# A change to a kernel

A Trainium2 kernel in raw Bass. Each change is traced through the code before it is run; then its result is given, and at the end why.

## The inputs

From the reference program:

~~~python
kernel_name = 'mk_conv_preact_d4_conv_nhwc128_e787d1'
~~~

The reference program's inputs, by name, type and shape:

~~~text
x: float32 [2, 128, 128, 128]
L0_conv_Wq: float32 [128, 128]
L0_conv_bq: float32 [128]
L0_conv_Wk: float32 [128, 128]
L0_conv_bk: float32 [128]
L0_conv_Wv: float32 [128, 128]
L0_conv_bv: float32 [128]
L0_conv_Wp: float32 [128, 128]
L0_conv_bp: float32 [128]
L0_conv_bias_table: float32 [2209, 4]
L1_conv_w1: float32 [128, 128, 16, 2]
L1_conv_w2: float32 [128, 128, 16, 2]
L1_conv_ff_w0: float32 [128, 512]
L1_conv_ff_b0: float32 [512]
L1_conv_ff_w1: float32 [512, 128]
L1_conv_ff_b1: float32 [128]
L1_conv_ln_g: float32 [128]
L1_conv_ln_b: float32 [128]
L2_conv_Wf: float32 [128, 128]
L2_conv_bf: float32 [128]
L2_conv_Wi: float32 [128, 128]
L2_conv_bi: float32 [128]
L2_conv_Wd: float32 [128, 128]
L2_conv_bd: float32 [128]
L2_conv_A_real: float32 [64, 7, 7]
L2_conv_A_imag: float32 [64, 7, 7]
L2_conv_B_real: float32 [64, 7, 7]
L2_conv_B_imag: float32 [64, 7, 7]
L3_conv_W_in: float32 [512, 128]
L3_conv_conv_w: float32 [256, 1, 3, 3]
L3_conv_conv_b: float32 [256]
L3_conv_x_proj_w: float32 [4, 40, 256]
L3_conv_dt_proj_w: float32 [4, 256, 8]
L3_conv_dt_proj_b: float32 [4, 256]
L3_conv_A_logs: float32 [1024, 16]
L3_conv_Ds: float32 [1024]
L3_conv_ln_w: float32 [256]
L3_conv_ln_b: float32 [256]
L3_conv_W_out: float32 [128, 256]
~~~

## The kernel

This version passes the check below. Parts that the changes do not touch are left out, as marked.

~~~python
from contextlib import ExitStack
import numpy as np
import concourse.bass as bass
from concourse import mybir
F32 = mybir.dt.float32
BF16 = mybir.dt.bfloat16
ALU = mybir.AluOpType
ACT = mybir.ActivationFunctionType
AXX = mybir.AxisListType.X
B, HW, C = 2, 128, 128
L = HW * HW
EPS = 1e-5
class Lane:
    def __init__(self, sem):
        self.sem, self.items, self.first = sem, [], []
        self.linked = False
    def do(self, fn, *args, after=(), **kw):
        if self.linked and self.items:
            after = [*after, (self, len(self.items) - 1)]
        self.items.append([fn, args, kw, [*self.first, *after], False])
        self.first = []
        return (self, len(self.items) - 1)
    def number(self):
        self.count, n = [], 0
        for it in self.items:
            n += it[4]
            self.count.append(n)
    def play(self, eng):
        seen = {}
        for fn, args, kw, after, marked in self.items:
# ... lines 31 to 35 left out
            for src, v in need.items():
                if v > seen.get(src, 0):
                    eng.wait_ge(src.sem, v)
# ... lines 39 to 47 left out
class Ring:
    def __init__(self, bufs):
        self.bufs, self.n = bufs, 0
        self.held = [[] for _ in bufs]
    def take(self):
        i = self.n % len(self.bufs)
        self.n += 1
        w, self.held[i] = self.held[i], []
        return i, self.bufs[i], w
class Core:
    def __init__(self, nc, ctx):
        self.nc, self.ctx = nc, ctx
        self.lanes = {}
        for n in ("pe", "act", "dve", "pool", "sp"):
            self.lanes[n] = Lane(ctx.enter_context(nc.semaphore(f"s_{n}")))
        self.chans = []
        self.words = 51600
        self.mem = ctx.enter_context(nc.sbuf_tensor("mem", [128, self.words], F32))
        self.ps = ctx.enter_context(nc.psum_tensor("ps", [128, 8, 512], F32))
        self.low = self.top = 0
        self.nchan = 0
    def chan(self):
        self.nchan += 1
        c = Chan(self.ctx.enter_context(self.nc.semaphore(f"d{self.nchan}")))
        self.chans.append(c)
        return c
    def buf(self, *shape, dt=F32, parts=128):
        n = int(np.prod(shape))
        words = n if dt == F32 else (n + 1) // 2
        assert self.top + words <= self.words, (self.top, words)
        a = self.mem[0:parts, self.top:self.top + words]
        self.top += words
        if dt != F32:
            a = a.bitcast(dt)
        if len(shape) == 2:
            a = a.rearrange("p (a b) -> p a b", a=shape[0])
        elif len(shape) == 3:
            a = a.rearrange("p (a b c) -> p a b c", a=shape[0], b=shape[1])
        return a
    def dma(self, chan, out, in_, after=(), lane="sp"):
        ln = self.lanes[lane]
        eng = {"sp": self.nc.sync, "pool": self.nc.gpsimd, "act": self.nc.scalar}[lane]
        chan.n += 16
        ln.do(lambda o=out, i=in_, s=chan.sem, e=eng: e.dma_start(o, i).then_inc(s, 16), after=after)
        return (chan, chan.n)
# ... lines 93 to 96 left out
        for ln in self.lanes.values():
# ... lines 98 to 100 left out
        for ln in self.lanes.values():
# ... lines 102 to 107 left out
        for ln in self.lanes.values():
# ... lines 109 to 126 left out
    nc, V, S, T = k.nc, k.lanes["dve"], k.lanes["act"], k.lanes["pe"]
    mv, sm = d["mv"], d["sm"]
# ... lines 129 to 141 left out
    t = V.do(nc.vector.scalar_tensor_tensor, out=d["nb"], in0=sm[:, 0:2], scalar=-1.0, in1=d["rs"],
             op0=ALU.mult, op1=ALU.mult, after=[t])
    return t
def first_stats(k, d, xin):
    nc, V = k.nc, k.lanes["dve"]
    ring = Ring([k.buf(4096) for _ in range(4)])
# ... lines 148 to 158 left out
def layer0(k, d, I, xin, xout):
    nc = k.nc
    V, S, T = k.lanes["dve"], k.lanes["act"], k.lanes["pe"]
    ps = k.ps
# ... lines 163 to 171 left out
    scale = 32 ** -0.5
# ... lines 173 to 178 left out
    xnr = Ring([k.buf(9, 8, 16) for _ in range(2)])
    chr_ = [k.chan() for _ in range(NO)]
    held = [[] for _ in range(NO)]
# ... lines 182 to 185 left out
    outr = Ring([k.buf(16, 128) for _ in range(2)])
# ... lines 187 to 199 left out
        w, held[i] = held[i], []
# ... lines 201 to 205 left out
        j, xn, w = xnr.take()
# ... lines 207 to 209 left out
        rs, nb = d["rs"][:, b:b + 1], d["nb"][:, b:b + 1]
        ts = []
# ... lines 212 to 253 left out
        xnr.held[j] = [t for t in tk]
# ... lines 255 to 257 left out
    st = {}
# ... lines 259 to 275 left out
        qi, qt = octs[b, 2 * wi + 1 + t]
# ... lines 277 to 281 left out
        j, tl, w = Tr.take()
# ... lines 283 to 287 left out
        Sp.held[i] = [tm]
        tn = V.do(nc.vector.tensor_scalar, mxc[:, 1:2], mxc[:, 0:1], -1.0, None, ALU.mult, after=[tm])
        st[n] = {"tn": tn, "T": (j, tl), "m": mxc}
# ... lines 291 to 297 left out
        j, tl = u["T"]
        pi, p, w = Pr.take()
# ... lines 300 to 302 left out
        Tr.held[j] = [te]
# ... lines 304 to 306 left out
        pi, p = u["P"]
        i, q, w = PTp.take()
        j, pt, w2 = PTr.take()
# ... lines 310 to 314 left out
        t2 = S.do(nc.scalar.copy, pt[:, 512:1024], q[:, 512:1024], after=[tt, *w2])
        Pr.held[pi] = [tt]
        PTp.held[i] = [t1, t2]
# ... lines 318 to 325 left out
        m, o_, w = wn["O"]
# ... lines 327 to 331 left out
        PTr.held[j] = [tt]
# ... lines 333 to 351 left out
        m, o_, oi, ob, t2 = wn["fin"]
        tt = T.do(nc.tensor.transpose, o_[:, 128:256], ob, d["ident"], after=[t2])
        Osb.held[oi] = [tt]
# ... lines 355 to 357 left out
        t3 = S.do(nc.scalar.activation, ot[:, 128 * t:128 * t + 128], o_[:, 128:256], ACT.Identity,
                  bias=bv4[:, 2:3], after=[tt, *w])
        misc.held[m] = [t3]
# ... lines 361 to 383 left out
    N = len(units) // B
# ... lines 385 to 390 left out
def layer1(k, d, I, xin, xout):
    nc = k.nc
    V, S, T, G_ = k.lanes["dve"], k.lanes["act"], k.lanes["pe"], k.lanes["pool"]
    ps = k.ps
    stats = d["stats2"]
    xn = k.buf(128, 128)
# ... lines 397 to 400 left out
    XT = Ring([k.buf(4, 128) for _ in range(2)])
# ... lines 402 to 408 left out
    t_c = k.dma(c0, idft, I["idft"])
# ... lines 410 to 421 left out
    sqr = Ring([over(512) for _ in range(2)])
    sdr = Ring([over(512) for _ in range(2)])
    yr = Ring([over(512) for _ in range(2)])
    xr = Ring([over(512) for _ in range(4)])
    outr = Ring([over(512) for _ in range(3)])
    cx = [k.chan() for _ in range(4)]
    cin = [k.chan() for _ in range(4)]
    cxr = [k.chan() for _ in range(4)]
    co = [k.chan() for _ in range(3)]
# ... lines 431 to 436 left out
    for b in range(B):
        rs, nb = d["rs"][:, b:b + 1], d["nb"][:, b:b + 1]
        tx = []
# ... lines 440 to 448 left out
        for dr in range(2):
# ... lines 450 to 467 left out
            for g in range(32):
# ... lines 469 to 472 left out
                    tt = T.do(nc.tensor.transpose, p[:, j * 128:(j + 1) * 128], src, d["ident"],
                              after=[*w, *(tx if dr else tx[0:2 * (g // 8) + 2])])
                xi, xt, w2 = XT.take()
# ... lines 476 to 483 left out
            for ky in range(16):
                i, p, w = Gp.take()
                o_ = p[:, 0:256]
# ... lines 487 to 499 left out
            def inverse(g, gi, gt, t_ev):
# ... lines 501 to 507 left out
                else:
                    o_ = hs[:, :, 4 * g:4 * g + 4]
# ... lines 510 to 515 left out
            for g in range(32):
# ... lines 517 to 521 left out
                gi, gt, w2 = gT.take()
# ... lines 523 to 531 left out
        h1p, h2p, mp = Ring(bank[0:3]), Ring(bank[3:5]), Ring(bank[5:8])
# ... lines 533 to 553 left out
        def f2(n):
# ... lines 555 to 560 left out
            j, h2, w2 = h2r.take()
# ... lines 562 to 564 left out
        def f3(n):
            j, h2, ev = u[n]["h2"]
            i, p, w = mp.take()
            tt = T.do(nc.tensor.matmul, p, d["avg"], h2, start=True, stop=True, after=[*w, ev])
            di, dd, w2 = ddr.take()
            t1 = V.do(nc.vector.tensor_tensor, dd, h2, p, ALU.subtract, after=[tt, ev, *w2])
            mp.held[i] = [t1]
            h2r.held[j] = [t1]
            qi, sq, w3 = sqr.take()
# ... lines 574 to 576 left out
        def f4(n):
            qi, sq, t2 = u[n]["sq"]
            i, p, w = mp.take()
            tt = T.do(nc.tensor.matmul, p, d["avg"], sq, start=True, stop=True, after=[*w, t2])
            sqr.held[qi] = [tt]
            si, sd, w2 = sdr.take()
            t1 = V.do(nc.vector.tensor_scalar, sd, p, EPS, None, ALU.add, after=[tt, *w2])
# ... lines 584 to 586 left out
        def f5(n):
            si, sd, t2 = u[n]["sd"]
            di, dd, t1 = u[n]["dd"]
            yi, y, w = yr.take()
            t3 = V.do(nc.vector.reciprocal, sd, sd, after=[t2])
            t4 = V.do(nc.vector.tensor_tensor, y, dd, sd, ALU.mult, after=[t3, *w])
            sdr.held[si] = [t4]
            ddr.held[di] = [t4]
            t5 = V.do(nc.vector.tensor_scalar, y, y, sm[:, 5:6], sm[:, 6:7], ALU.mult, ALU.add, after=[t4])
            xi, x, tl = u[n]["x"]
            oi, o_, w = outr.take()
            t6 = G_.do(nc.gpsimd.tensor_tensor, o_, y, x, ALU.add, after=[t5, tl, *w])
            yr.held[yi] = [t6]
            xr.held[xi] = [t6]
            t7 = V.do(nc.vector.bn_stats, stats[:, b, n * 6:n * 6 + 6], o_, after=[t6])
            ds = k.dma(co[oi], xout[:, b, n * 512:(n + 1) * 512], o_, after=[t6])
# ... lines 603 to 611 left out
def layer2(k, d, I, xin, xout):
    nc = k.nc
    V, S, T, P = k.lanes["dve"], k.lanes["act"], k.lanes["pe"], k.lanes["pool"]
    stats = d["stats2"]
    N = 512
# ... lines 617 to 628 left out
    V.linked = P.linked = True
# ... lines 630 to 640 left out
    for _ in range(2):
# ... lines 642 to 654 left out
    def load(n):
# ... lines 656 to 659 left out
        t1 = k.dma(c[1], s["xc"], xin[:, :, sl], after=fr)
# ... lines 661 to 663 left out
        for b in range(B):
            for h in range(2):
                t3 = k.dma(c[3], s["res"][64 * b:64 * b + 64, h, :], xin[64 * h:64 * h + 64, b, sl], after=fr)
        loads[n] = (t0, t1, t2, t3)
    load(0)
    for n in range(NC):
# ... lines 670 to 672 left out
        for ln in (V, S, T, P):
            ln.first = ln.first + list(fr)
        sp = {}
        for i, (nm, w) in enumerate((("Ar", kern[:, 0, :]), ("Ai", nk[:, 0, :]), ("Br", kern[:, 1, :]),
                                     ("Bi", nk[:, 1, :]))):
# ... lines 678 to 680 left out
        for b in range(B):
            t["xc"] = S.do(nc.scalar.activation, s["xc"][:, b, :], s["xc"][:, b, :], ACT.Identity,
                           bias=d["nb"][:, b:b + 1], scale=d["rs"][:, b:b + 1], after=[t_xc])
# ... lines 684 to 689 left out
        for gi, gn in enumerate(("f", "g", "e")):
            for h in range(2):
# ... lines 692 to 701 left out
                else:
                    ev = S.do(nc.scalar.activation, s[gn][:, h, :], p, ACT.Sigmoid,
                              bias=bg[:, 2 * gi + h:2 * gi + h + 1], after=[tt, t_bg])
# ... lines 705 to 709 left out
        for h in range(2):
            t["xp"] = S.do(nc.scalar.activation, s["xp"][:, h, :], s["xp"][:, h, :], ACT.Identity,
                           bias=pk[:, 2 * h + 1:2 * h + 2], scale=pk[:, 2 * h:2 * h + 1], after=[t_xp, t_pk])
# ... lines 713 to 716 left out
        for h, nm in enumerate(("Ar", "Ai")):
            t["A"] = V.do(nc.vector.tensor_tensor, s["A"][:, h, :], s["u3"], sp[nm][1], ALU.mult, after=[t["u3"]])
# ... lines 719 to 748 left out
        P.do(nc.gpsimd.tensor_tensor, s["w2"][:, 0, :], s["p12"], ii, ALU.mult)
        t["w2"] = P.do(nc.gpsimd.tensor_tensor, s["w2"][:, 1, :], s["m22"], ii, ALU.mult)
        P.do(nc.gpsimd.tensor_tensor, s["w2"][:, 0, :], s["e"][:, 0, :], s["w2"][:, 0, :], ALU.subtract,
             after=[t["w2"]])
        t["Mv"] = P.do(nc.gpsimd.tensor_tensor, s["w2"][:, 1, :], s["e"][:, 1, :], s["w2"][:, 1, :], ALU.add)
# ... lines 754 to 756 left out
        v("b1", "u3", ALU.subtract, "u2", "u3", "u2")
# ... lines 758 to 774 left out
        v("b2", "u2", ALU.subtract, "b2", "b2", "u2")
        v("u1", "a2", ALU.mult, "u3", "a2", "u3")
        v("u2", "a2", ALU.mult, "m2", "a2", "m2")
        v("u2", "b2", ALU.subtract, "u2", "u2", "b2")
# ... lines 779 to 786 left out
        v("b2", "b2", ALU.subtract, "u3", "b2", "u3")
        al = s["u4"].unsqueeze(1).broadcast_to([128, 2, N])
        be = s["b2"].unsqueeze(1).broadcast_to([128, 2, N])
        t["r1"] = V.do(nc.vector.tensor_tensor, s["w2"], s["w2"], al, ALU.mult, after=[t["Mv"], t["u4"]])
        t["r2"] = P.do(nc.gpsimd.tensor_tensor, s["sp"], s["sp"], be, ALU.mult, after=[t["b2"], t["Mv"]])
        if n + 1 < NC:
            load(n + 1)
        t["r3"] = P.do(nc.gpsimd.tensor_tensor, s["w2"], s["w2"], s["sp"], ALU.add, after=[t["r1"], t["r2"]])
        oi, o_, w = outs.take()
        t["o"] = P.do(nc.gpsimd.tensor_tensor, o_, s["w2"], s["res"], ALU.add, after=[t["r3"], tr, *w])
        for h in range(2):
            t["st"] = V.do(nc.vector.bn_stats, d["statp"][:, h, n * 6:n * 6 + 6], o_[:, h, :], after=[t["o"]])
        for b in range(B):
            for h in range(2):
                td = k.dma(couts[oi], xout[64 * h:64 * h + 64, b, n * N:(n + 1) * N],
                           o_[64 * b:64 * b + 64, h, :], after=[t["o"]])
        outs.held[oi] = [t["st"], td]
        done[n % 2] = [t["st"], t["o"], t["xp"], tt]
    V.linked = P.linked = False
    mvp = k.buf(2, 2)
    for h in range(2):
        ta = V.do(nc.vector.bn_aggr, mvp[:, h, :], d["statp"][:, h, :], after=[t["st"]])
    for b in range(B):
        for h in range(2):
            tt = T.do(nc.tensor.matmul, bank[4][64 * h:64 * h + 64, 2 * b:2 * b + 2],
                      d["ident"][:, 64 * b:64 * b + 64], mvp[:, h, :], start=True, stop=True,
                      after=[ta, *pr.held[0]])
    return V.do(nc.vector.tensor_copy, d["mv"].rearrange("p a b -> p (a b)"), bank[4][:, 0:4], after=[tt])
def layer3(k, d, I, xin, xout):
    nc = k.nc
    V, S, T, P = k.lanes["dve"], k.lanes["act"], k.lanes["pe"], k.lanes["pool"]
    ps = k.ps
    U, Y = d["U"], d["Y"]
# ... lines 820 to 822 left out
    c0 = k.chan()
# ... lines 824 to 830 left out
    for st in strips.bufs:
        t_z = V.do(nc.vector.memset, st, 0.0)
    craw = [k.chan() for _ in range(2)]
    u1 = Ring([k.buf(4, 32, 32) for _ in range(2)])
    u2 = Ring([k.buf(4, 32, 32) for _ in range(2)])
    cu1 = [k.chan() for _ in range(2)]
    cu2 = [k.chan() for _ in range(2)]
    pr = Ring([ps[:, i, :] for i in range(8)])
    rl = {}
    order = [(b, g) for b in range(B) for g in range(4)]
    def load1(n):
# ... lines 842 to 845 left out
        rl[n] = (i, rw, o, r1 - r0, k.dma(craw[i], rw[:, o:o + r1 - r0, :].rearrange("p a b -> p (a b)"),
                                          xin[:, b, r0 * 128:r1 * 128], after=w))
    load1(0)
    for n, (b, g) in enumerate(order):
        i, rw, o, nr, ld = rl.pop(n)
        j, st, w = strips.take()
        if g in (0, 3) and n > 1:
            t_z = V.do(nc.vector.memset, st[:, 0 if g == 0 else 33, :], 0.0, after=w)
        tn = S.do(nc.scalar.activation, st[:, o:o + nr, 1:129], rw[:, o:o + nr, :], ACT.Identity,
                  bias=d["nb"][:, b:b + 1], scale=d["rs"][:, b:b + 1], after=[ld, *w, t_z])
        raws.held[i] = [tn]
        if n + 1 < len(order):
            load1(n + 1)
        for h in range(2):
            a1, o1, w1 = u1.take()
            a2, o2, w2 = u2.take()
            for r4 in range(8):
                pi, p, wp_ = pr.take()
                for tap in range(9):
                    dy, dx = tap // 3, tap % 3
                    tt = T.do(nc.tensor.matmul, p.rearrange("p (r c) -> p r c", r=4),
                              cwb[:, tap, h * 128:(h + 1) * 128],
                              st[:, 4 * r4 + dy:4 * r4 + dy + 4, dx:dx + 128],
                              start=(tap == 0), stop=(tap == 8), after=[*wp_, tn, t_cw, t_z])
                ev = S.do(nc.scalar.activation, o1[:, :, 4 * r4:4 * r4 + 4, :],
                          p.rearrange("p (r a c) -> p a r c", r=4, a=4), ACT.Silu,
                          bias=cb[:, h:h + 1], after=[tt, *w1])
                pr.held[pi] = [ev]
            for a in range(4):
                ln, eng = (V, nc.vector) if a % 2 else (P, nc.gpsimd)
                t_c = ln.do(eng.tensor_copy, o2[:, a, :, :], o1[:, a, :, :].rearrange("p r c -> p c r"),
                            after=[ev, *w2])
                if a == 2:
                    t_c2 = t_c
            d1 = k.dma(cu1[a1], U[0, b, h, :, g * 4096:(g + 1) * 4096], o1.rearrange("p a r c -> p (a r c)"),
                       after=[ev])
            d2 = k.dma(cu2[a2], U[1, b, h].rearrange("p (a q l) -> p a q l", a=4, q=4)[:, :, g, :],
                       o2.rearrange("p a r c -> p a (r c)"), after=[t_c, t_c2])
            u1.held[a1] = [t_c, t_c2, d1]
            u2.held[a2] = [d2]
# ... lines 886 to 897 stand in the diff
    R1 = k.buf(TL)
    Mb = k.buf(TL, dt=BF16)
    S3r = Ring([k.buf(TL, dt=BF16) for _ in range(2)])
# ... lines 901 to 928 stand in the diff
        if first:
            i, bufs, w = par.take()
            k.dma(cpar[i], bufs[0].rearrange("p a b -> p (a b)"), I["xproj"][kk], after=w)
            k.dma(cpar[i], bufs[1][96:104, :], I["dtw"][kk], after=w)
            tp = k.dma(cpar[i], bufs[2].rearrange("p a b -> p (a b)"), I["par"][kk], after=w)
            ta = S.do(nc.scalar.activation, bufs[3], bufs[2][:, :, 0:16], ACT.Exp, after=[tp, *w])
            ta = V.do(nc.vector.tensor_scalar, bufs[3], bufs[3], -1.0, None, ALU.mult, after=[ta])
            parn[b, kk] = (i, bufs, tp, ta)
        e["par"] = parn[b, kk]
        i, u, w = ur.take()
# ... lines 939 to 966 stand in the diff
                tt = T.do(nc.tensor.matmul, p[:, q * 512:(q + 1) * 512], dtw[96:104, h * 128:(h + 1) * 128],
# ... lines 968 to 1004 stand in the diff
            t = S.do(nc.scalar.activation, a[:, h, :], de[:, h, :], ACT.Exp, scale=A[:, h, m:m + 1],
                     after=[td, ta, *w])
        r["dA"] = (j, a, t)
        qi, dq, tq = e["du"]
        bj, bb, tb = r["B"]
        j, q, w = dBu.take()
        t2 = P.do(nc.gpsimd.tensor_tensor, q, dq, bb.unsqueeze(1).broadcast_to([128, 2, TL]), ALU.mult,
                  after=[tq, tb, *w])
        Bb.held[bj] = [t2]
        r["dBu"] = (j, q, t2)
# ... lines 1015 to 1020 stand in the diff
        r = E[it]
# ... lines 1022 to 1108 stand in the diff
    lnp = k.buf(2, 2)
    c0 = k.chan()
# ... lines 1111 to 1217 stand in the diff
    with ExitStack() as ctx:
        k = Core(nc, ctx)
        d = {}
        d["grp"] = k.buf(128)
        d["ident"] = k.buf(128)
        d["avg"] = k.buf(128)
        d["rs"] = k.buf(2)
        d["nb"] = k.buf(2)
        d["mv"] = k.buf(2, 2)
        d["sm"] = k.buf(8)
        d["stats"] = k.buf(2, 192)
# ... lines 1229 to 1235 stand in the diff
        d["t_const"] = k.dma(cc, d["avg"], I["avg"])
        k.low = k.top
        t = first_stats(k, d, xin)
        t = norm_params(k, d, d["stats"], [t])
        x = xin
        fns = LAYERS
        for n, lay in enumerate(layers):
            k.phase()
            y = out if n == len(layers) - 1 else scratch[n % 2]
            t = fns[lay](k, d, I, x, y)
            if n < len(layers) - 1:
                k.phase()
                norm_params(k, d, d["stats"], [t], aggregate=lay != 2)
            x = y
        k.play()
def _rel_index():
    q = np.arange(256)
    o, cb, r, c = np.meshgrid(np.arange(4), np.arange(2), np.arange(8), np.arange(16), indexing="ij")
    rk, ck = (8 * o + r).ravel(), (16 * cb + c).ravel()
    rq, cq = 8 + q // 32, q % 32
    return (47 * (rq[:, None] - rk + 23) + cq[:, None] - ck + 23) % (47 * 47)
def _lay(inputs):
    g = {n: np.asarray(a) for n, a in inputs.items()}
    f = np.float32
    I = {"x": np.ascontiguousarray(g["x"].transpose(3, 0, 1, 2).reshape(128, B, L))}
    for n in "qkvp":
        I["w" + n] = np.ascontiguousarray(g[f"L0_conv_W{n}"].T)
    I["b0"] = np.stack([g[f"L0_conv_b{n}"] for n in "qkvp"], 1)
    t = g["L0_conv_bias_table"].T[:, _rel_index()]
    I["rel"] = np.ascontiguousarray(t.reshape(4, 2, 128, 1024).transpose(2, 1, 0, 3).reshape(128, 8192))
    a = np.arange(128)
    I["grp"] = (a[:, None] // 4 == a // 4).astype(f) / 4
    I["ident"] = np.eye(128, dtype=f)
    I["avg"] = np.full((128, 128), 1 / 128, f)
    I["wf"] = np.ascontiguousarray(np.stack([g[f"L1_conv_w{n}"].transpose(0, 2, 3, 1) for n in (1, 2)])
                                   .reshape(2, 128, 4096))
    y, m = np.arange(128), np.arange(16)
    th = 2 * np.pi * ((y[:, None] * m) % 128) / 128
    n_ = 128 ** -0.5
    I["dft"] = (np.stack([np.sin(th), np.cos(th), -np.sin(th)], 2).reshape(128, 48) * n_).astype(f)
    w = np.where(m == 0, 1.0, 2.0) * n_
    I["idft"] = np.stack([w * np.cos(th), -w * np.sin(th)], 2).reshape(128, 32).T.astype(f)
    I["ff0"] = g["L1_conv_ff_w0"]
    I["ff1"] = g["L1_conv_ff_w1"].reshape(4, 128, 128).transpose(1, 0, 2).reshape(128, 512)
    I["b1"] = np.concatenate([g["L1_conv_ff_b0"].reshape(4, 128).T] +
                             [g["L1_conv_" + n][:, None] for n in ("ff_b1", "ln_g", "ln_b")], 1)
    I["wg"] = np.concatenate([g[f"L2_conv_W{n}"] for n in "fid"], 1)
    bg = [g[f"L2_conv_b{n}"][64 * h:64 * h + 64] for n in "fid" for h in range(2)]
    I["bg"] = np.stack([np.concatenate([v, v]) for v in bg], 1)
    kern = np.zeros((128, 4, 2, 64), f)
    for i, n in enumerate("AB"):
        re, im = (g[f"L2_conv_{n}_{p}"].reshape(64, 49).T[:, None, :] for p in ("real", "imag"))
        kern[0:49, i], kern[64:113, i] = re, im
        kern[0:49, 2 + i], kern[64:113, 2 + i] = im, re
    I["kern"] = kern.reshape(128, 512)
    p, q = np.arange(49) // 7, np.arange(49) % 7
    u = np.arange(128)
    ph = (u[None, :, None] * (60 + p)[:, None, None] + u[None, None, :] * (60 + q)[:, None, None]) % 128
    ph = (2 * np.pi * ph / 128).reshape(49, L)
    basis = np.zeros((128, L), f)
    basis[0:49], basis[64:113] = np.cos(ph), np.sin(ph)
    I["basis"] = basis
    win = g["L3_conv_W_in"].T
    I["winx"], I["winz"] = win[:, 0:256], win[:, 256:512]
# ... lines 1300 to 1316 stand in the diff
def _build(nc, arrays, layers=(0, 1, 2, 3)):
    I = {n[3:]: nc.dram_tensor(n, a.shape, mybir.dt.from_np(a.dtype), kind="ExternalInput").ap()
         for n, a in arrays.items()}
    out = nc.dram_tensor("out_dram", (128, B, L), F32, kind="ExternalOutput").ap()
    scratch = [nc.dram_tensor(f"scr{i}", (128, B, L), F32).ap() for i in range(2)]
    program(nc, I, I["x"], scratch, out, layers)
def kernel(**inputs):
    import concourse.bacc as _bacc
    from concourse.bass_utils import run_bass_kernel_spmd as _run
    arrays = {f"in_{n}": np.ascontiguousarray(a) for n, a in _lay(inputs).items()}
    nc = _bacc.Bacc("TRN2", target_bir_lowering=False, num_devices=1)
    _build(nc, arrays)
    r = _run(nc, [arrays], core_ids=[0])
    return np.ascontiguousarray(r.results[0]["out_dram"].reshape(128, B, HW, HW).transpose(1, 2, 3, 0))
~~~

## The check

Each version is built for the chip and then run in the instruction-level simulator with its race detector on. The run must end, and the outputs must be finite and agree with the reference within bounds. A version can fail by a data race, a semaphore race, a deadlock, NaN or inf, wrong values, a read of memory that it has not written, or a refusal by the build. The simulator fills memory that was never written with NaN and refuses most reads of bytes that still belong to an earlier tile.

## Change 1, to the kernel above

~~~diff
--- before.py
+++ after.py
@@ -886,12 +886,15 @@
         strips.held[j] = [tt]
     k.phase()
     TL = 1024
-    NCH = L // TL
-    selw = k.buf(32, 128, dt=BF16)
+    NCH, NB = L // TL, TL // 128
+    selw = k.buf(16, 128, dt=BF16)
     c0 = k.chan()
     t_sel = k.dma(c0, selw.rearrange("p a b -> p (a b)"), I["sel"])
-    par = Ring([(k.buf(2, 104), k.buf(256), k.buf(2, 18), k.buf(2, 16)) for _ in range(2)])
+    par = Ring([(k.buf(2, 120), k.buf(256), k.buf(2, 18), k.buf(2, 16)) for _ in range(2)])
     cpar = [k.chan() for _ in range(2)]
+    dsum = k.buf(2, 4)
+    cds = k.chan()
+    t_ds = k.dma(cds, dsum.rearrange("p a b -> p (a b)"), I["ds"])
     ur = Ring([k.buf(2, TL) for _ in range(2)])
     cu = [k.chan() for _ in range(2)]
     X = k.buf(TL)
@@ -901,28 +904,28 @@
     dl = Ring([k.buf(2, TL) for _ in range(2)])
     du = Ring([k.buf(2, TL) for _ in range(2)])
     tmp = k.buf(2, TL)
-    Bb = Ring([k.buf(TL) for _ in range(2)])
-    Cb = Ring([k.buf(TL) for _ in range(3)])
-    dA = Ring([k.buf(2, TL) for _ in range(2)])
-    dBu = Ring([k.buf(2, TL) for _ in range(2)])
-    hr = Ring([k.buf(2, TL) for _ in range(2)])
-    hcr = Ring([k.buf(2, TL) for _ in range(2)])
-    yo = Ring([k.buf(2, TL) for _ in range(1)])
-    yp = Ring([k.buf(2, TL) for _ in range(1)])
+    CT = Ring([k.buf(NB, 24) for _ in range(2)])
+    Bb = Ring([k.buf(TL) for _ in range(3)])
+    dA = Ring([k.buf(2, TL) for _ in range(3)])
+    dBu = Ring([k.buf(2, TL) for _ in range(3)])
+    hr = Ring([k.buf(2, TL) for _ in range(3)])
+    accr = Ring([k.buf(NB, 256) for _ in range(2)])
+    cacc, cy = [k.chan() for _ in range(2)], [k.chan() for _ in range(2)]
     state = k.buf(2, 16)
-    cy, cyp = [k.chan() for _ in range(1)], [k.chan() for _ in range(1)]
     pp = Ring([ps[:, 0:2, :].rearrange("p a b -> p (a b)"), ps[:, 2:4, :].rearrange("p a b -> p (a b)")])
-    yps = ps[:, 4:8, :].rearrange("p (h a) b -> p h (a b)", h=2)
+    hT = Ring([ps[:, 4 + i, :].rearrange("p (j c) -> p j c", j=2) for i in range(4)])
     chunks = []
     for b in range(B):
-        for kk in (0, 2, 1, 3):
+        for kk in range(4):
             cs = range(NCH) if kk < 2 else range(NCH - 1, -1, -1)
             chunks += [(b, kk, c, n == 0) for n, c in enumerate(cs)]
     C_ = {}
     held_X, held_M, held_tmp = [], [], []
     parn = {}
-    y_free = [[]]
     y_done = {}
+    for o in range(2):
+        t_D = V.do(nc.vector.tensor_tensor, dsum[:, :, o:o + 1], dsum[:, :, o:o + 1], dsum[:, :, o + 2:o + 3],
+                   ALU.add, after=[t_ds])
     def fetch(n):
         b, kk, c, first = chunks[n]
         e = C_[n] = {}
@@ -939,28 +942,47 @@
         for h in range(2):
             t = k.dma(cu[i], u[:, h, :], U[kk % 2, b, h, :, c * TL:(c + 1) * TL], after=w)
         e["u"] = (i, u, t)
+    def y_rows(b, kk, c):
+        return Y[kk % 2, b, c * TL:(c + 1) * TL, :].rearrange("(j p) d -> p j d", p=128)
     def prep(n):
+        b, kk, c, first = chunks[n]
         e = C_[n]
         pi, (xp, dtw, pc, A), tp, ta = e["par"]
         ui, u, tu = e["u"]
+        ai, acc, w_acc = accr.take()
+        if kk >= 2:
+            t_acc = k.dma(cacc[ai], acc, y_rows(b, kk, c), after=[*w_acc, y_done[b, kk - 2, c]])
         i, p, w = pp.take()
         for q in range(2):
             for h in range(2):
-                tt = T.do(nc.tensor.matmul, p[0:104, q * 512:(q + 1) * 512], xp[:, h, :],
+                tt = T.do(nc.tensor.matmul, p[0:120, q * 512:(q + 1) * 512], xp[:, h, :],
                           u[:, h, q * 512:(q + 1) * 512], start=(h == 0), stop=(h == 1), after=[*w, tu, tp])
-        tX = S.do(nc.scalar.copy, X[0:104, :], p[0:104, :], after=[tt, *held_X])
-        pp.held[i] = [tX]
+        tX = S.do(nc.scalar.copy, X[0:120, :], p[0:120, :], after=[tt, *held_X])
         si, S3, w3 = S3r.take()
-        t1 = S.do(nc.scalar.copy, S3[0:96, :], X[0:96, :], after=[tX, *w3])
-        t2 = P.do(nc.gpsimd.tensor_tensor, R1[0:96, :], X[0:96, :], S3[0:96, :], ALU.subtract, after=[t1, *held_M])
-        t3 = S.do(nc.scalar.copy, Mb[0:96, :], R1[0:96, :], after=[t2, *held_M])
-        t4 = P.do(nc.gpsimd.tensor_tensor, R1[64:96, :], R1[64:96, :], Mb[64:96, :], ALU.subtract, after=[t3])
-        t5 = S.do(nc.scalar.copy, S3[32:64, :], Mb[32:64, :], after=[t3, t2])
-        t6 = S.do(nc.scalar.copy, S3[64:96, :], R1[64:96, :], after=[t4])
-        e["S3"] = (si, S3, [t5, t6])
-        held_M[:] = [t5, t6]
+        t1 = S.do(nc.scalar.copy, S3[0:96, :], p[0:96, :], after=[*w3])
+        pp.held[i] = [t1]
+        yield
+        t2 = V.do(nc.vector.tensor_tensor, R1[64:96, :], X[64:96, :], S3[64:96, :], ALU.subtract,
+                  after=[t1, tX, *held_M])
+        t3 = S.do(nc.scalar.copy, Mb[64:96, :], R1[64:96, :], after=[t2, *held_M])
+        t4 = V.do(nc.vector.tensor_tensor, S3[32:64, :], X[32:64, :], S3[32:64, :], ALU.subtract, after=[t1, tX])
+        yield
+        t5 = V.do(nc.vector.tensor_tensor, S3[64:96, :], R1[64:96, :], Mb[64:96, :], ALU.subtract,
+                  after=[t3, t2])
+        e["S3"] = (si, S3, [t1, t4, t5])
+        held_M[:] = [t5]
+        yield
+        i, p, w = pp.take()
+        for j in range(NB):
+            tt = T.do(nc.tensor.transpose, p[:, 24 * j:24 * j + 24], X[96:120, j * 128:(j + 1) * 128],
+                      d["ident"][96:120, 96:120], after=[*w, tX])
+        ci, ct, w = CT.take()
+        t6 = S.do(nc.scalar.copy, ct.rearrange("p a b -> p (a b)"), p[:, 0:24 * NB], after=[tt, *w])
+        pp.held[i] = [t6]
+        e["CT"] = (ci, ct, t6)
+        t_ct = tt
+        yield
         di, de, wd = dl.take()
-        qi, dq, wq_ = du.take()
         for h in range(2):
             i, p, w = pp.take()
             for q in range(2):
@@ -968,37 +990,58 @@
                           X[96:104, q * 512:(q + 1) * 512], start=True, stop=True, after=[*w, tX])
             bias = pc[:, h, 16:17]
             t7 = S.do(nc.scalar.activation, tmp[:, h, :], p, ACT.Abs, bias=bias, after=[tt, *held_tmp])
-            t8 = S.do(nc.scalar.activation, de[:, h, :], p, ACT.Relu, bias=bias, after=[tt, *wd])
+            t8 = V.do(nc.vector.tensor_scalar, de[:, h, :], p, bias, 0.0, ALU.add, ALU.max, after=[tt, t7, *wd])
             pp.held[i] = [t8]
-        held_X[:] = [tt, t2]
+            yield
+        held_X[:] = [tt, t2, t4, t_ct]
         t9 = S.do(nc.scalar.activation, tmp, tmp, ACT.Exp, scale=-1.0, after=[t7])
         t10 = S.do(nc.scalar.activation, tmp, tmp, ACT.Ln, bias=1.0, after=[t9])
+        yield
         t11 = P.do(nc.gpsimd.tensor_tensor, de, de, tmp, ALU.add, after=[t10, t8])
+        held_tmp[:] = [t11]
+        yield
+        qi, dq, wq_ = du.take()
         t12 = P.do(nc.gpsimd.tensor_tensor, dq, de, u, ALU.mult, after=[t11, tu, *wq_])
-        held_tmp[:] = [t11]
         e["dl"], e["du"] = (di, de, t11), (qi, dq, t12)
+        last_u = [t12, tt]
+        yield
+        if kk < 2:
+            for h in range(2):
+                t13 = S.do(nc.scalar.mul, tmp[:, h, :], u[:, h, :], dsum[:, h, kk:kk + 1], after=[t11, t_D, tu])
+            for g in range(2):
+                yield
+                i, p, w = pp.take()
+                for j in range(4):
+                    for h in range(2):
+                        tt = T.do(nc.tensor.transpose, p[:, j * 256 + h * 128:j * 256 + h * 128 + 128],
+                                  tmp[:, h, (4 * g + j) * 128:(4 * g + j + 1) * 128], d["ident"], after=[*w, t13])
+                t_acc = S.do(nc.scalar.copy, acc[:, 4 * g:4 * g + 4, :].rearrange("p a b -> p (a b)"), p,
+                             after=[tt, *w_acc])
+                pp.held[i] = [t_acc]
+            held_tmp[:] = [t11, tt]
+            last_u.append(t13)
+        ur.held[ui] = last_u
+        e["acc"] = (ai, acc, t_acc)
+        e["acc_t"] = [t_acc] * NB
     iters = [(n, m) for n in range(len(chunks)) for m in range(16)]
     E = {}
     def bc(it):
         n, m = iters[it]
-        e = C_[n]
-        si, S3, ts = e["S3"]
-        r = E[it] = {}
-        for nm, ring, row in (("B", Bb, m), ("C", Cb, 16 + m)):
-            i, p, w = pp.take()
-            for q in range(2):
-                tt = T.do(nc.tensor.matmul, p[:, q * 512:(q + 1) * 512], selw[0:96, row, :],
-                          S3[0:96, q * 512:(q + 1) * 512], start=True, stop=True, after=[*w, *ts, t_sel])
-            j, o_, w2 = ring.take()
-            ev = S.do(nc.scalar.copy, o_, p, after=[tt, *w2])
-            pp.held[i] = [ev]
-            r[nm] = (j, o_, ev)
+        si, S3, ts = C_[n]["S3"]
+        i, p, w = pp.take()
+        for q in range(2):
+            tt = T.do(nc.tensor.matmul, p[:, q * 512:(q + 1) * 512], selw[0:96, m, :],
+                      S3[0:96, q * 512:(q + 1) * 512], start=True, stop=True, after=[*w, *ts, t_sel])
+        j, o_, w2 = Bb.take()
+        ev = S.do(nc.scalar.copy, o_, p, after=[tt, *w2])
+        pp.held[i] = [ev]
+        E[it] = {"B": (j, o_, ev)}
         if m == 15:
             S3r.held[si] = [tt]
     def ex(it):
         n, m = iters[it]
         e, r = C_[n], E[it]
-        _, (xp, dtw, pc, A), tp, ta = e["par"]
+        pi, (xp, dtw, pc, A), tp, ta = e["par"]
         di, de, td = e["dl"]
         j, a, w = dA.take()
         for h in range(2):
@@ -1015,6 +1058,8 @@
         if m == 15:
             dl.held[di] = [t]
             du.held[qi] = [t2]
+            par.held[pi] = [t]
+    st_t = {}
     def scan(it):
         n, m = iters[it]
         b, kk, c, first = chunks[n]
@@ -1022,87 +1067,64 @@
         j, a, ta = r["dA"]
         i, q, tq = r["dBu"]
         hj, hb, w = hr.take()
-        step = 1 if kk < 2 else -1
+        step, end = (1, TL - 1) if kk < 2 else (-1, 0)
         for h in range(2):
             t = V.do(nc.vector.tensor_tensor_scan, hb[:, h, ::step], a[:, h, ::step], q[:, h, ::step],
                      0.0 if first else state[:, h, m:m + 1], ALU.mult, ALU.add, after=[ta, tq, *w, *st_t.get(m, [])])
         dA.held[j] = [t]
         dBu.held[i] = [t]
-        end = TL - 1 if kk < 2 else 0
-        r["h"] = (hj, hb, t)
-        r["end"] = end
-    st_t = {}
+        r["h"] = (hj, hb, t, end)
     def outp(it):
         n, m = iters[it]
-        r = E[it]
-        hj, hb, t = r["h"]
-        end = r["end"]
+        b, kk, c, first = chunks[n]
+        e, r = C_[n], E.pop(it)
+        hj, hb, t, end = r["h"]
+        ci, ct, t_ct = e["CT"]
+        ai, acc, t_acc = e["acc"]
         ts = V.do(nc.vector.tensor_copy, state[:, :, m:m + 1], hb[:, :, end:end + 1], after=[t])
         st_t[m] = [ts]
-        cj, cc, tc_ = r["C"]
-        gj, hc, w = hcr.take()
-        ln, eng = (P, nc.gpsimd) if m in POOLC else (V, nc.vector)
-        t2 = ln.do(eng.tensor_tensor, hc, hb, cc.unsqueeze(1).broadcast_to([128, 2, TL]), ALU.mult,
-                   after=[t, tc_, *w])
-        Cb.held[cj] = [t2]
-        hr.held[hj] = [t2, ts]
-        r["hc"] = (gj, hc, t2)
-    POOLC = (3, 7, 11, 15)
-    def acc(it):
-        n, m = iters[it]
-        b, kk, c, first = chunks[n]
-        r, e = E.pop(it), C_[n]
-        gj, hc, t2 = r["hc"]
-        for h in range(2):
-            for q in range(2):
-                tt = T.do(nc.tensor.matmul, yps[:, h, q * 512:(q + 1) * 512], d["ident"],
-                          hc[:, h, q * 512:(q + 1) * 512], start=(m == 0), stop=(m == 15),
-                          after=[t2, *y_free[0]])
-        hcr.held[gj] = [tt]
+        for g in range(NB // 2):
+            i, p, w = hT.take()
+            for j in range(2):
+                for h in range(2):
+                    l0 = (2 * g + j) * 128
+                    tt = T.do(nc.tensor.transpose, p[:, j, h * 128:(h + 1) * 128], hb[:, h, l0:l0 + 128],
+                              d["ident"], after=[*w, t])
+            for j in range(2):
+                q = 2 * g + j
+                ty = V.do(nc.vector.scalar_tensor_tensor, out=acc[:, q, :], in0=p[:, j, :],
+                          scalar=ct[:, q, 8 + m:9 + m], in1=acc[:, q, :], op0=ALU.mult, op1=ALU.add,
+                          after=[tt, t_ct, e["acc_t"][q]])
+                e["acc_t"][q] = ty
+            hT.held[i] = [ty]
+        hr.held[hj] = [tt, ts]
         if m == 15:
-            pi, (xp, dtw, pc, A), tp, ta = e["par"]
-            ui, u, tu = e["u"]
-            oi, o_, w = yo.take()
-            for h in range(2):
-                t3 = V.do(nc.vector.scalar_tensor_tensor, out=o_[:, h, :], in0=u[:, h, :],
-                          scalar=pc[:, h, 17:18], in1=yps[:, h, :], op0=ALU.mult, op1=ALU.add,
-                          after=[tt, *w])
-            y_free[0] = [t3]
-            ur.held[ui] = [t3]
-            par.held[pi] = [t3, tt, r["dA"][2]]
-            dst = Y[kk % 2, b]
-            if kk >= 2:
-                qi, prev, w = yp.take()
-                for h in range(2):
-                    tl = k.dma(cyp[qi], prev[:, h, :], dst[h, :, c * TL:(c + 1) * TL],
-                               after=[*w, y_done[b, kk - 2, c]])
-                t3 = P.do(nc.gpsimd.tensor_tensor, o_, o_, prev, ALU.add, after=[t3, tl])
-                yp.held[qi] = [t3]
-            for h in range(2):
-                td = k.dma(cy[oi], dst[h, :, c * TL:(c + 1) * TL], o_[:, h, :], after=[t3])
+            CT.held[ci] = [ty]
+            td = k.dma(cy[ai], y_rows(b, kk, c), acc, after=[ty])
             y_done[b, kk, c] = td
-            yo.held[oi] = [td]
+            accr.held[ai] = [td]
     NI = len(iters)
     fetch(0)
-    prep(0)
+    for _ in prep(0):
+        pass
     fetch(1)
-    for s in range(NI + 4):
-        if 0 <= s - 3 < NI:
-            acc(s - 3)
+    going = None
+    for s in range(NI + 3):
         if s < NI:
             n, m = iters[s]
-            if m == 8 and n + 1 < len(chunks):
-                prep(n + 1)
+            if m == 3 and n + 1 < len(chunks):
+                going = prep(n + 1)
+            if going is not None:
+                next(going, None)
             bc(s)
         if 0 <= s - 1 < NI:
             ex(s - 1)
         if 0 <= s - 2 < NI:
             scan(s - 2)
-            outp(s - 2)
         if 0 <= s - 3 < NI:
-            n, m = iters[s - 3]
-            if m == 15 and n + 2 < len(chunks):
-                fetch(n + 2)
+            outp(s - 3)
+        if s < NI and m == 15 and n + 2 < len(chunks):
+            fetch(n + 2)
     k.phase()
     wz = k.buf(256)
     wo = k.buf(2, 128)
@@ -1111,107 +1133,101 @@
     k.dma(c0, wz, I["winz"])
     k.dma(c0, wo.rearrange("p a b -> p (a b)"), I["wout"])
     t_c = k.dma(c0, lnp.rearrange("p a b -> p (a b)"), I["lnp"])
-    Y1 = [k.buf(128, 128) for _ in range(2)]
-    cY1 = [k.chan() for _ in range(2)]
     N = 512
-    xr = Ring([k.buf(N) for _ in range(4)])
+    xr = Ring([k.buf(N) for _ in range(6)])
     xnr = Ring([k.buf(N) for _ in range(2)])
-    yr = Ring([k.buf(2, N) for _ in range(4)])
-    sqr = Ring([k.buf(2, N) for _ in range(2)])
-    zr = Ring([k.buf(2, N) for _ in range(3)])
-    sdr = Ring([k.buf(N) for _ in range(2)])
-    outr = Ring([k.buf(N) for _ in range(2)])
-    cx, cyr, co = [k.chan() for _ in range(4)], [k.chan() for _ in range(4)], [k.chan() for _ in range(2)]
+    yr = Ring([k.buf(4, 256) for _ in range(5)])
+    y2r = Ring([k.buf(4, 256) for _ in range(4)])
+    bsr = Ring([(k.buf(4, 6), k.buf(4, 2), k.buf(4)) for _ in range(3)])
+    gr = Ring([k.buf(2, N) for _ in range(3)])
+    zr = Ring([k.buf(2, N) for _ in range(5)])
+    outr = Ring([k.buf(N) for _ in range(3)])
+    cx, cyr = [k.chan() for _ in range(6)], [k.chan() for _ in range(5)]
+    cy2, co = [k.chan() for _ in range(4)], [k.chan() for _ in range(3)]
     bk = [ps[:, i, :] for i in range(8)]
-    mp, zp, op = Ring(bk[0:3]), Ring(bk[3:6]), Ring(bk[6:8])
-    y_last = []
-    for b in range(B):
+    tp_, zp, op = Ring(bk[0:4]), Ring(bk[4:6]), Ring(bk[6:8])
+    u = {}
+    def g0(n):
+        b, r = n // 32, n % 32
+        i, x, w = xr.take()
+        tx = k.dma(cx[i], x, xin[:, b, r * N:(r + 1) * N], after=w)
+        j, y, w = yr.take()
+        ty = k.dma(cyr[j], y, Y[0, b, r * N:(r + 1) * N, :].rearrange("(a p) d -> p a d", p=128), after=w)
+        j2, y2, w = y2r.take()
+        ty2 = k.dma(cy2[j2], y2, Y[1, b].rearrange("(w h) d -> w h d", h=128)[:, 4 * r:4 * r + 4, :], after=w)
+        u[n] = {"x": (i, x, tx), "y": (j, y, ty), "y2": (j2, y2, ty2)}
+    def g1(n):
+        e, b = u[n], n // 32
+        i, x, tx = e["x"]
+        j, y, ty = e["y"]
+        j2, y2, ty2 = e["y2"]
+        t1 = P.do(nc.gpsimd.tensor_tensor, y, y, y2, ALU.add, after=[ty, ty2])
+        y2r.held[j2] = [t1]
+        e["y1"] = t1
+        q, xn, w = xnr.take()
+        t2 = V.do(nc.vector.tensor_scalar, xn, x, d["rs"][:, b:b + 1], d["nb"][:, b:b + 1], ALU.mult, ALU.add,
+                  after=[tx, *w])
+        zi, z, w = zr.take()
         for h in range(2):
-            tY = k.dma(cY1[h], Y1[h].rearrange("p a b -> p (a b)"), Y[1, b, h], after=y_last)
-            y_last2 = tY
-            if h == 0:
-                tY0 = tY
-        u = {}
-        def g0(n):
-            i, x, w = xr.take()
-            tx = k.dma(cx[i], x, xin[:, b, n * N:(n + 1) * N], after=w)
-            j, y, w = yr.take()
-            for h in range(2):
-                ty = k.dma(cyr[j], y[:, h, :], Y[0, b, h, :, n * N:(n + 1) * N], after=w)
-            u[n] = {"x": (i, x, tx), "y": (j, y, ty)}
-        def g1(n):
-            i, x, tx = u[n]["x"]
-            j, y, ty = u[n]["y"]
-            for h in range(2):
-                yv = y[:, h, :].rearrange("p (r w) -> p r w", r=4)
-                t1 = V.do(nc.vector.tensor_tensor, yv, yv,
-                          Y1[h][:, :, 4 * n:4 * n + 4].rearrange("p w r -> p r w"), ALU.add, after=[ty, tY0, tY])
-            u[n]["y1"] = t1
-            q, xn, w = xnr.take()
-            t2 = S.do(nc.scalar.activation, xn, x, ACT.Identity, bias=d["nb"][:, b:b + 1],
-                      scale=d["rs"][:, b:b + 1], after=[tx, *w])
-            zi, z, w = zr.take()
-            for h in range(2):
-                m, p, w2 = zp.take()
-                tt = T.do(nc.tensor.matmul, p, wz[:, h * 128:(h + 1) * 128], xn, start=True, stop=True,
-                          after=[t2, *w2, t_c])
-                t3 = S.do(nc.scalar.activation, z[:, h, :], p, ACT.Silu, after=[tt, *w])
-                zp.held[m] = [t3]
-            xnr.held[q] = [tt]
-            u[n]["z"] = (zi, z, t3)
-        def g2(n):
-            j, y, ty = u[n]["y"]
-            m, p, w = mp.take()
-            for h in range(2):
-                tt = T.do(nc.tensor.matmul, p, d["avg"], y[:, h, :], start=(h == 0), stop=(h == 1),
-                          after=[u[n]["y1"], *w])
-            for h in range(2):
-                t1 = V.do(nc.vector.scalar_tensor_tensor, out=y[:, h, :], in0=p, scalar=-0.5, in1=y[:, h, :],
-                          op0=ALU.mult, op1=ALU.add, after=[tt])
-            mp.held[m] = [t1]
-            qi, sq, w = sqr.take()
-            t2 = S.do(nc.scalar.activation, sq, y, ACT.Square, after=[t1, *w])
-            u[n]["sq"] = (qi, sq, t2)
-            u[n]["yd"] = t1
-        def g3(n):
-            qi, sq, t2 = u[n]["sq"]
-            m, p, w = mp.take()
-            for h in range(2):
-                tt = T.do(nc.tensor.matmul, p, d["avg"], sq[:, h, :], start=(h == 0), stop=(h == 1), after=[t2, *w])
-            sqr.held[qi] = [tt]
-            si, sd, w = sdr.take()
-            t1 = V.do(nc.vector.tensor_scalar, sd, p, 0.5, EPS, ALU.mult, ALU.add, after=[tt, *w])
-            mp.held[m] = [t1]
-            t2 = S.do(nc.scalar.activation, sd, sd, ACT.Sqrt, after=[t1])
-            t3 = V.do(nc.vector.reciprocal, sd, sd, after=[t2])
-            j, y, ty = u[n]["y"]
-            zi, z, tz = u[n]["z"]
-            t4 = P.do(nc.gpsimd.tensor_tensor, y, y, sd.unsqueeze(1).broadcast_to([128, 2, N]), ALU.mult,
-                      after=[t3, u[n]["yd"], t2])
-            sdr.held[si] = [t4]
-            for h in range(2):
-                t5 = V.do(nc.vector.tensor_scalar, y[:, h, :], y[:, h, :], lnp[:, h, 0:1], lnp[:, h, 1:2],
-                          ALU.mult, ALU.add, after=[t4, t_c])
-            t6 = V.do(nc.vector.tensor_tensor, z, z, y, ALU.mult, after=[t5, tz])
-            yr.held[j] = [t6]
-            m, p, w = op.take()
-            for h in range(2):
-                tt = T.do(nc.tensor.matmul, p, wo[:, h, :], z[:, h, :], start=(h == 0), stop=(h == 1),
-                          after=[t6, *w])
-            zr.held[zi] = [tt]
-            oi, o_, w = outr.take()
-            xi, x, tx = u[n]["x"]
-            t7 = V.do(nc.vector.tensor_tensor, o_, x, p, ALU.add, after=[tt, *w])
-            op.held[m] = [t7]
-            xr.held[xi] = [t7]
-            td = k.dma(co[oi], xout[:, b, n * N:(n + 1) * N], o_, after=[t7])
-            outr.held[oi] = [td]
-            u[n]["end"] = t7
-        for s in range(32 + 3):
-            for lag, f in ((0, g0), (1, g1), (2, g2), (3, g3)):
-                if 0 <= s - lag < 32:
-                    f(s - lag)
-        y_last = [u[31]["y1"]]
+            m, p, w2 = zp.take()
+            tt = T.do(nc.tensor.matmul, p, wz[:, h * 128:(h + 1) * 128], xn, start=True, stop=True,
+                      after=[t2, *w2, t_c])
+            t3 = S.do(nc.scalar.activation, z[:, h, :], p, ACT.Silu, after=[tt, *w])
+            zp.held[m] = [t3]
+        xnr.held[q] = [tt]
+        e["z"] = (zi, z, t3)
+    def g2(n):
+        e = u[n]
+        j, y, ty = e["y"]
+        si, (bs, mv, sd), w = bsr.take()
+        for a in range(4):
+            t1 = V.do(nc.vector.bn_stats, bs[:, a, :], y[:, a, :], after=[e["y1"], *w])
+        for a in range(4):
+            t1 = V.do(nc.vector.bn_aggr, mv[:, a, :], bs[:, a, :], after=[t1])
+        t1 = V.do(nc.vector.tensor_scalar, sd, mv[:, :, 1], EPS, None, ALU.add, after=[t1])
+        t1 = S.do(nc.scalar.activation, sd, sd, ACT.Sqrt, after=[t1])
+        t1 = V.do(nc.vector.reciprocal, sd, sd, after=[t1])
+        e["st"] = (si, mv, sd, t1)
+    def g3(n):
+        e = u[n]
+        j, y, ty = e["y"]
+        si, mv, sd, t1 = e["st"]
+        for a in range(4):
+            t2 = V.do(nc.vector.tensor_scalar, y[:, a, :], y[:, a, :], mv[:, a, 0:1], sd[:, a:a + 1],
+                      ALU.subtract, ALU.mult, after=[t1])
+        bsr.held[si] = [t2]
+        gi, g, wg_ = gr.take()
+        for h in range(2):
+            m, p, w = tp_.take()
+            for a in range(4):
+                tt = T.do(nc.tensor.transpose, p[:, a * 128:(a + 1) * 128], y[:, a, h * 128:(h + 1) * 128],
+                          d["ident"], after=[t2, *w])
+            t3 = S.do(nc.scalar.activation, g[:, h, :], p, ACT.Identity, bias=lnp[:, h, 1:2],
+                      scale=lnp[:, h, 0:1], after=[tt, t_c, *wg_])
+            tp_.held[m] = [t3]
+        yr.held[j] = [tt]
+        zi, z, tz = e["z"]
+        t4 = P.do(nc.gpsimd.tensor_tensor, z, z, g, ALU.mult, after=[t3, tz])
+        gr.held[gi] = [t4]
+        e["g"] = t4
+    def g4(n):
+        e, b = u.pop(n), n // 32
+        zi, z, tz = e["z"]
+        m, p, w = op.take()
+        for h in range(2):
+            tt = T.do(nc.tensor.matmul, p, wo[:, h, :], z[:, h, :], start=(h == 0), stop=(h == 1),
+                      after=[e["g"], *w])
+        zr.held[zi] = [tt]
+        oi, o_, w = outr.take()
+        xi, x, tx = e["x"]
+        t7 = V.do(nc.vector.tensor_tensor, o_, x, p, ALU.add, after=[tt, *w])
+        op.held[m] = [t7]
+        xr.held[xi] = [t7]
+        outr.held[oi] = [k.dma(co[oi], xout[:, b, (n % 32) * N:(n % 32 + 1) * N], o_, after=[t7])]
+    for s in range(64 + 4):
+        for lag, f in ((4, g4), (3, g3), (2, g2), (1, g1), (0, g0)):
+            if 0 <= s - lag < 64:
+                f(s - lag)
     return None
 LAYERS = {0: layer0, 1: layer1, 2: layer2, 3: layer3}
 def program(nc, I, xin, scratch, out, layers=(0, 1, 2, 3)):
@@ -1229,7 +1245,7 @@
         d["stats2"] = d["stats"]
         d["statp"] = d["stats"]
         d["U"] = nc.dram_tensor("U", (2, B, 2, 128, L), F32).ap()
-        d["Y"] = nc.dram_tensor("Y", (2, B, 2, 128, L), F32).ap()
+        d["Y"] = nc.dram_tensor("Y", (2, B, L, 256), F32).ap()
         cc = k.chan()
         k.dma(cc, d["grp"], I["grp"])
         k.dma(cc, d["ident"], I["ident"])
@@ -1300,17 +1316,21 @@
     I["convw"] = g["L3_conv_conv_w"].reshape(256, 9).T.reshape(2304)
     half = lambda v: v.reshape(2, 128, *v.shape[1:])
     I["convb"] = half(g["L3_conv_conv_b"]).T
-    xp = g["L3_conv_x_proj_w"].transpose(0, 2, 1)
-    xp = np.concatenate([xp[:, :, 8:40]] * 3 + [xp[:, :, 0:8]], 2)
-    I["xproj"] = xp.reshape(4, 2, 128, 104).transpose(0, 2, 1, 3).reshape(4, 128, 208)
+    xp = np.zeros((4, 256, 120), f)
+    pw = g["L3_conv_x_proj_w"].transpose(0, 2, 1)
+    for q in range(3):
+        xp[:, :, 32 * q:32 * q + 16] = pw[:, :, 8:24]
+    xp[:, :, 96:104], xp[:, :, 104:120] = pw[:, :, 0:8], pw[:, :, 24:40]
+    I["xproj"] = xp.reshape(4, 2, 128, 120).transpose(0, 2, 1, 3).reshape(4, 128, 240)
+    I["ds"] = g["L3_conv_Ds"].reshape(4, 2, 128).transpose(2, 1, 0).reshape(128, 8)
     I["dtw"] = g["L3_conv_dt_proj_w"].transpose(0, 2, 1)
     par = np.concatenate([g["L3_conv_A_logs"].reshape(4, 256, 16), g["L3_conv_dt_proj_b"].reshape(4, 256, 1),
                           g["L3_conv_Ds"].reshape(4, 256, 1)], 2)
     I["par"] = par.reshape(4, 2, 128, 18).transpose(0, 2, 1, 3).reshape(4, 128, 36)
-    sel = np.zeros((128, 32, 128), mybir.dt.np(BF16))
-    for r in range(32):
+    sel = np.zeros((128, 16, 128), mybir.dt.np(BF16))
+    for r in range(16):
         sel[[r, 32 + r, 64 + r], r, :] = 1
-    I["sel"] = sel.reshape(128, 4096)
+    I["sel"] = sel.reshape(128, 2048)
     I["lnp"] = np.stack([half(g["L3_conv_ln_w"]), half(g["L3_conv_ln_b"])], 2).transpose(1, 0, 2).reshape(128, 4)
     I["wout"] = g["L3_conv_W_out"].T.reshape(2, 128, 128).transpose(1, 0, 2).reshape(128, 256)
     return I
~~~

### Trace

1. The diff, in order.
 - Setup: `selw` halves; `xproj` widens to 120 columns; `dsum`/`cds` are new.
 - Rings: `CT`, three-deep `Bb`/`dA`/`dBu`/`hr`, and `accr` with `cacc`/`cy` replace `Cb`, `hcr`, `yo`, `yp`. `yps` (banks 4-7) becomes the four-bank ring `hT`.
 - Direction order becomes 0,1,2,3. `prep` becomes a generator. `bc` drops C, and `outp` absorbs `acc`.
 - Driver: `prep(n+1)` starts at m == 3, `outp` lags by 3, `fetch` moves to m == 15.
 - Final phase: g0..g4 over 64 units, with `bn_stats` and transposes.
 - `Y` becomes (2, B, L, 256). Host layouts for `xproj`, `ds` and `sel` change.

2. Host layout. `xp` columns 0:16, 32:48 and 64:80 hold B (8:24), 96:104 hold dt, 104:120 hold C (24:40); the rest are zero. The transpose of `X[96:120]` gives 24 columns with C at 8+m, and `scalar=ct[:, q, 8 + m:9 + m]` reads exactly that. Row r of `sel` takes 32q+r with r < 16, the B rows. `ds` transposes to (128, 2, 4), matching `dsum`. Widths 240 and 2048 match the buffers.

3. Space in the scan phase, in words. Constants 784, `selw` 1024, `par` 1128, `dsum` 8, `ur` 4096, `X`/`R1` 2048, `Mb` 512, `S3r` 1024, `dl`/`du` 8192, `tmp` 2048, `CT` 384, `Bb` 3072, `dA`/`dBu`/`hr` 18432, `accr` 4096, `state` 32. The total is 46880 of 51600. The final phase is about half of that.

4. Does the generator finish before its results are read? Yields: after t1, after t4, after t5, after CT, two in the dt loop, after t10, after t11, after t12, then two for kk < 2. That is eleven yields, so twelve `next` calls, m = 3..14. `bc` of chunk n+1 reads `e["S3"]` at the following m = 0. Every `pp.take()` sets `pp.held[i]` before the next yield, so interleaved `bc` calls find an accurate ring.

5. Is `accr` taken too early? `prep(n+1)` reuses chunk n-1's slot at s = 16n+3. `outp` for (n-1, 15) runs at s = 16(n-1)+15+3 = 16n+2 and sets `accr.held[ai] = [td]`. One step of margin suffices. `CT` is taken three calls later. For kk < 2 the S copies wait on `w_acc`; for kk >= 2 the load does.

6. Y in DRAM. The load waits on `y_done[b, kk - 2, c]`. With order 0,1,2,3 direction kk-2 finished emission a whole direction earlier, so the key exists and the token is a full DMA count. A second store on `cy[ai]` comes only after the first has been waited for through `w_acc`, so no other increment can satisfy that wait. `cacc[ai]` is likewise reused only after the V accumulates that waited on it.

7. The split into three bf16 parts. t1 copies p into all 96 rows of `S3`. t4 turns rows 32:64 into X minus hi. t2, t3, t5 produce the third part in 64:96, with t5 after t2 has read it. `R1` and `Mb` are written and read only on 64:96. Each V instruction's two SBUF inputs start in one quadrant, so the hang that the Trainium skill's VectorE page describes for inputs in different quadrants does not arise. `held_X = [tt, t2, t4, t_ct]` covers all readers of `X`. t1 names no PE wait, but tX, ahead of it on the strict-FIFO ScalarE, already waited for `tt`.

8. PSUM sharing in the dt loop. t7 on S and t8 on V read the same pair of banks. The Trainium skill's PSUM page counts two engines' reads of one bank and quadrant as a collision. t8 carries `after=[tt, t7, *wd]`, so it starts after t7 completes, and `pp.held` takes t8.

9. `de` reuse: `dl.held[di] = [t]` names only the S exponential, while t12 on Pool also reads `de`. Could t8 of chunk n+1 overwrite while t12 of n-1 reads? t7 of n+1 waits on `held_tmp`, containing t11 of chunk n; t11(n) follows t12(n-1) in the Pool lane, whose single counter must pass t12's place. t8 waits on t7. Closed, on the usual counter meaning.

10. `tmp` and `u`. t13 overwrites `tmp` after t11, transposes wait on the last t13, and `held_tmp` gains their `tt`. `last_u` holds t12, the dt matmul that follows the xproj matmuls, and t13. `par.held = [t]`: the last exponential waits t11, which waited t8, the last reader of `pc`. `nc.scalar.mul` with a `[P,1]` operand is legal for ScalarE, where the Trainium skill says scale may be a per-partition pointer; whether this wrapper takes it is not printed.

11. `outp`. A group of four fp32 transposes fills one bank of 512 columns. Both V reads wait on the last `tt`; TensorE completes in program order. `hT.held[i] = [ty]` guards the next write. Each acc slice chains through `acc_t[q]`, starting from the load or copy. `hr.held = [tt, ts]` covers PE and V readers: `scan(it)` runs at step it+2 and `outp(it-3)` at step it. `state` is copied at 16n+m+3 and read at 16(n+1)+m+2 through `st_t`.

12. CT transposes: K = 24 at partition 96, identity slice `[96:120, 96:120]`, all eight in one row tile and one bank, 192 columns fully written before t6 reads them. D is added once: `dsum` column kk holds D[kk]+D[kk+2], used only for kk < 2, and both directions read the same `U`.

13. Final phase indexing. `y` at (p, a) is l = 512r+128a+p; `y2` at (w, a) is index w*128+4r+a. The removed code paired the same indices. Each transpose lands at a*128+p, matching `x` at r*512. Mean and variance come from `bn_stats` over 256 channels, equal to the old halved sums.

14. Final phase rings. `yr` has 5 and is freed at n+3; `y2r` 4, freed at n+1; `zr` 5, taken at n+1 and freed at n+4; `xr` 6, freed at n+4. All are freed before retaking. tp_, zp and op use disjoint banks 0-3, 4-5, 6-7. `bsr` is held by t2, the last reader of `mv` and `sd`. The phase boundary's waits are left out; they take in channels through `k.chans`, an unseen detail.

15. Every `after` names an item emitted earlier, so lanes that play in program order cannot form a cycle. The riskiest access is the reuse of `accr`, closed by `accr.held[ai] = [td]` at 16n+2, ahead of the take at 16n+3; next is the shared read of t7 and t8, closed by t7 in t8's waits. No fault was found, so a pass is forecast, with the operand of `nc.scalar.mul` as the residual doubt.

Verdict before the run: it passes the check (chance of passing: 86 in 100).

### Result

The version passed the check.

## Why change 1 passed

A near version failed with a data race:

~~~text
RaceCondition: Single-core race (core 0)
WRITE(mem) without proper synchronization with prior op READ(mem) that updates d60 to 16, but this WRITE only waited on d60 >= 0. The prior op is SDMA packets on HWDGE queue of SP (qSPDynamicHW) engines 0,1,2,3,4,5,6,7,8,9,10,11,12,13,14,15 (#721 on engine 0).
Prior Instruction I-185202 :  SP DMACopy wait:S[s_dve]>=6439 out=[dt.float32@Y_set:[[256, 128], [32768, 8], [1, 256]]] in=[dt.float32@mem_set+42752:[[51600, 128], [256, 8], [1, 256]]] queue=qSPDynamicHW mode=Copy oob_is_err=True cce_op=AluOpType.bypass single_packet=False ant_dge_precooked=True  update:S[d60]+=16
[cut]
~~~

From that version to this one:

~~~diff
--- before.py
+++ after.py
@@ -1113,5 +1113,5 @@
         if s < NI:
             n, m = iters[s]
-            if m == 2 and n + 1 < len(chunks):
+            if m == 3 and n + 1 < len(chunks):
                 going = prep(n + 1)
             if going is not None:
~~~

The tightest place is the two-slot ring `accr`. In the driver, `prep(n + 1)` is called before `outp(s - 3)` within one step.

The store of chunk n-1 is emitted by `outp` at s = 16(n-1)+15+3 = 16n+2, and there `accr.held[ai] = [td]` records it. With `if m == 3`, the `accr.take()` in `prep(n + 1)` happens at 16n+3, so `w_acc` contains that store. The S copies that fill `acc` when `kk < 2`, or the load on `cacc[ai]` otherwise, then wait for it.

The near version differs only in `m == 2`. Its take falls at 16n+2, ahead of `outp` in that same step, so it gets a list without the store. The message fits. The prior read starts at mem word 42752, which is slot 0 of `accr` when the printed buffers are added up. It writes the first 1024 rows of Y and raises d60 to 16, so it is chunk 0's store. The next user of slot 0 is chunk 2, taken at s = 18, just before that store is emitted. Hence the write "only waited on d60 >= 0". The writer is not named; it is likely an S copy of `prep(2)`, where kk is 0.

The deciding rule comes from the code and the message: where nothing else orders a ring slot's next writer after its last reader, the slot must be taken after that reader has been put in `held`.

On a chip. No chip run of this version is shown, and a pass in the simulator leaves that open.

The trace in hindsight. The forecast was right. Step 5 decided it: it computed 16n+2 for the store and 16n+3 for the take, and the near version removes exactly that one step. Step 15 named the same access as the riskiest. Step 3's sums recount: 42752 words lie ahead of `accr`, as in the message, and 46880 in all. Step 4's eleven yields and twelve calls also recount. The pass settles step 10's doubt about `nc.scalar.mul` with a `[P,1]` operand, as far as the build and simulator go. Step 14 left the phase boundary to omitted lines; the pass shows only that no fault was reported there.

To carry over. When a generator that takes ring slots is started at a chosen step of a software pipeline, compare its first step, and its place within that step, with the point where the slot's last reader is recorded in `held`. Here one step earlier dropped the wait on the store.
